# A change to a kernel

A Trainium2 kernel in raw Bass. Each change is traced through the code before it is run; then its result is given, and at the end why.

## The inputs

The reference program's inputs, by name, type and shape:

~~~text
L0_attn_hidden_state: float32 [1, 2048, 512]
L0_attn_Wq: float32 [512, 512]
L0_attn_bq: float32 [512]
L0_attn_Wk: float32 [512, 32]
L0_attn_bk: float32 [32]
L0_attn_Wv: float32 [512, 32]
L0_attn_bv: float32 [32]
L0_attn_Wo: float32 [512, 512]
L0_attn_bo: float32 [512]
L0_ffn_gate_weight: float32 [64, 512]
L0_ffn_w_gate: float32 [64, 512, 192]
L0_ffn_w_up: float32 [64, 512, 192]
L0_ffn_w_down: float32 [64, 192, 512]
~~~

## The kernel

This version passes the check below. Parts that the changes do not touch are left out, as marked.

~~~python
import concourse.bass as bass
from concourse import mybir
from contextlib import ExitStack
import math
class Tally:
    def __init__(self):
        self.base, self.n = 0, 0
    def up(self):
        self.n += 1
        return 1
    def now(self):
        return self.base + self.n
    def enter(self, trip, per_trip):
        self.start, self.per_trip = self.base + self.n, per_trip
        self.base, self.n = self.start + trip * per_trip, 0
    def leave(self, trips):
        assert self.n == self.per_trip, (self.n, self.per_trip)
        self.base, self.n = self.start + trips * self.per_trip, 0
def wait(eng, sem, value):
    if not isinstance(value, int) or value > 0:
        eng.wait_ge(sem, value)
def sandwich_block(nc, x, Wq, bq, Wk, bk, Wv, bv, Wo, bo, gate_w, w_gate, w_up, w_down, out):
    f32, f32r, i32 = mybir.dt.float32, mybir.dt.float32r, mybir.dt.int32
    u32, f16, bf16 = mybir.dt.uint32, mybir.dt.float16, mybir.dt.bfloat16
    ALU, ACT, AX = mybir.AluOpType, mybir.ActivationFunctionType, mybir.AxisListType
    ds = bass.ds
    P = 128
    S, HID = x.shape
    D = Wk.shape[1]
    HEADS = HID // D
    TT = S // P
    assert TT == HEADS
    KC = HID // P
    QB = 512
    NQB = S // QB
    NKT = S // P
    STEPS = NQB * NKT // 2
    SPB = NKT // 2
    STAT0, STATN = 3, 3
    NSTAT = TT * NQB
    PVLAG = 3
    STACK = 3 * D + 2
    SCALE = float(D) ** -0.5
    LIFT = 12 * math.log(2) / SCALE
    EPS = 1e-5
    LOWEST = -3.0e38
    E, _, INTER = w_gate.shape
    TOPK = 8
    CAP = S
    DUMMY = E * CAP
    MAXT = S * TOPK // P + E
    LEN = MAXT + 8
    RING = 4
    IH = INTER // 2
    q_hi_dram = nc.dram_tensor("q_hi_dram", (HID, S), f32, kind="Internal").ap()
    q_lo_dram = nc.dram_tensor("q_lo_dram", (HID, S), f32, kind="Internal").ap()
    xn_dram = nc.dram_tensor("xn_dram", (S + P, HID), f32, kind="Internal").ap()
    moe_dram = nc.dram_tensor("moe_dram", (S + P, HID), f32, kind="Internal").ap()
    slot_dram = nc.dram_tensor("slot_dram", (DUMMY + P, 2), i32, kind="Internal").ap()
    with ExitStack() as ctx:
        def sb(name, shape, dt=f32):
            return ctx.enter_context(nc.sbuf_tensor(name, shape, dt))
        def sem(name):
            return ctx.enter_context(nc.semaphore(name))
        ident = sb("ident", [P, P])
        ones = sb("ones", [P, P])
        before = sb("before", [P, P])
# ... lines 68 to 84 left out
        x_sb = sb("x_sb", [P, TT, HID])
        stats = sb("stats", [P, TT, 6])
        meanvar = sb("meanvar", [P, TT, 2])
        rstd = sb("rstd", [P, TT])
        xnT = sb("xnT", [P, KC, S])
        q_hi = sb("q_hi", [P, 2, QB], f32r)
        q_lo = sb("q_lo", [P, 2, QB], f32r)
        k_round = q_hi[0:3 * D, :, :]
        k_stack = sb("k_stack", [STACK, S], f32r)
        q_stack = sb("q_stack", [STACK, 2, S], f32r)
        v_parts = sb("v_parts", [P, NKT, 3 * D + 1], bf16)
        probs = sb("probs", [P, 4, 2 * QB])
        k_full, q_full, xn_sb = (probs[:, i, :].rearrange("p (a n) -> p a n", a=2) for i in range(3))
        k_full = k_full[0:3 * D, :, :]
        v_full, v_rest = (probs[:, 3, i * QB:(i + 1) * QB].rearrange("p (t d) -> p t d", d=D) for i in range(2))
        probs_hi = wq_sb[:, :, :].bitcast(f16)
        probs_lo = sb("probs_lo", [P, 4, 2 * QB], f16)
        part_max = sb("part_max", [P, TT, NQB])
        neg_max = sb("neg_max", [P, TT])
# ... lines 104 to 159 left out
        bank = [ctx.enter_context(nc.psum_tensor(f"bank{i}", [P, 512], f32)) for i in range(4, 8)]
        wide = [ctx.enter_context(nc.psum_tensor(f"wide{i}", [P, 1024], f32)) for i in range(2)]
# ... lines 162 to 171 left out
        q_stored = [sem("q_stored0"), sem("q_stored1")]
        q_in = [sem("q_in0"), sem("q_in1")]
        max_in = [sem("max_in0"), sem("max_in1")]
        scores_ready, probs_ready, hi_ready, lo_ready, lo_ready_pool, pv_done, o_ready, o_taken = map(
            sem, ("scores_ready", "probs_ready", "hi_ready", "lo_ready", "lo_ready_pool", "pv_done", "o_ready", "o_taken"))
        stat_ready, stat_taken, neg_max_ready, max_rows_ready = map(sem, ("stat_ready", "stat_taken", "neg_max_ready", "max_rows_ready"))
        side_ready, side_taken, side_taken_act = map(sem, ("side_ready", "side_taken", "side_taken_act"))
        head_out, proj_ready, x1_ready, ln2_ready, xn2_ready, xn2_stored, xn2T_ready, x1_kept = map(
            sem, ("head_out", "proj_ready", "x1_ready", "ln2_ready", "xn2_ready", "xn2_stored", "xn2T_ready", "x1_kept"))
        neg_top_ready, top_exp_ready, chosen_ready, chosen_added, slots_ready, slots_stored = map(
            sem, ("neg_top_ready", "top_exp_ready", "chosen_ready", "chosen_added", "slots_ready", "slots_stored"))
        list_psum, list_step, lists_ready = sem("list_psum"), sem("list_step"), sem("lists_ready")
        w_load = [sem(f"w_load{i}") for i in range(RING)]
        w_ready, tiles_done = sem("w_ready"), sem("tiles_done")
        slot_in = [sem(f"slot_in{i}") for i in range(4)]
        rows_got = [sem(f"rows_got{i}") for i in range(4)]
        rowsT_psum, rowsT_ready, in_done, silu_ready, act_ready, actT_psum, actT_ready, out_ready, rows_added = map(
            sem, ("rowsT_psum", "rowsT_ready", "in_done", "silu_ready", "act_ready", "actT_psum", "actT_ready", "out_ready", "rows_added"))
        experts_done, slots_kept, table_ready = sem("experts_done"), sem("slots_kept"), sem("table_ready")
        y_in = [sem(f"y_in{i}") for i in range(4)]
        y_stats, y_rstd, y_norm, y_sum, out_stored = map(sem, ("y_stats", "y_rstd", "y_norm", "y_sum", "out_stored"))
        block = ctx.enter_context(nc.Block())
        S_BUF = wide
        M_BUF = bank[0:2]
        O_BUF, SIDE = bank[2], bank[3]
        GU, TX, TH, DN = [wide[0][:, 0:512], wide[0][:, 512:1024]], [wide[1][:, 0:512], wide[1][:, 512:1024]], \
            bank[0], [bank[1], bank[2]]
        def side_use(h, j):
            return 5 * h - 3 + j if not (isinstance(h, int) and h == HEADS) else 5 * h - 4 + j
        def side_dve(h, j):
            return 4 * h - 2 + j if not (isinstance(h, int) and h == HEADS) else 4 * h - 3 + j
        def w_in_at(ring_slot, c):
            return w_in[:, ds(ring_slot * (KC * 2 * INTER) + c * 2 * INTER, 2 * INTER)]
        def load_expert(sp, e, r):
            dst = w_in[:, r * KC * 2 * INTER:(r + 1) * KC * 2 * INTER].rearrange("p (c g i) -> p c g i", c=KC, g=2)
            for g, w in enumerate((w_gate, w_up)):
                sp.dma_start(dst[:, :, g, :], w[ds(e * HID, HID), :].rearrange("(p c) i -> p c i", c=KC)).then_inc(w_load[r], 16)
            sp.dma_start(w_out[:, r * 2 * HID:(r + 1) * 2 * HID].rearrange("p (c n) -> p c n", c=2),
                         w_down[ds(e * INTER, INTER), :].rearrange("(p c) n -> p c n", c=2)).then_inc(w_load[r], 16)
        w_gate, w_up, w_down = (w.rearrange("e k n -> (e k) n") for w in (w_gate, w_up, w_down))
        @block.sync
        def _(sp):
            xt = x.rearrange("(t p) n -> p t n", p=P)
            for i in range(4):
                sp.dma_start(x_sb[:, 4 * i:4 * i + 4, :], xt[:, 4 * i:4 * i + 4, :]).then_inc(x_in[i], 16)
                if i == 0:
                    sp.dma_start(gate_sb[:, :], gate_w).then_inc(gate_in, 16)
            for j in range(3):
                sp.dma_start(wk_sb[:, :, j * D:(j + 1) * D], Wk.rearrange("(c p) n -> p c n", p=P)).then_inc(wk_in, 16)
                sp.dma_start(bk_sb[j * D:(j + 1) * D, :], bk.rearrange("(d o) -> d o", o=1)).then_inc(bias_in, 16)
            for g in range(KC):
                sp.dma_start(bq_sb[:, g:g + 1], bq[g * P:(g + 1) * P].rearrange("(p o) -> p o", o=1)).then_inc(bias_in, 16)
            sp.dma_start(bv_sb[:, :], bv.partition_broadcast(P)).then_inc(bias_in, 16)
            sp.dma_start(bo_sb[:, :], bo.partition_broadcast(P)).then_inc(bias_in, 16)
            sp.dma_start(wq_sb[:, :, :], Wq.rearrange("(c p) n -> p c n", p=P)).then_inc(wq_in, 16)
            sp.dma_start(wv_sb[:, :, :], Wv.rearrange("(c p) n -> p c n", p=P)).then_inc(wv_in, 16)
            sp.dma_start(wo_sb[:, :, :], Wo.rearrange("(c p) n -> p c n", p=P)).then_inc(wo_in, 16)
            for n in range(KC * NQB):
                g, b = divmod(n, NQB)
                sp.wait_ge(q_split, 2 * (n + 1))
                sp.dma_start(q_hi_dram[g * P:(g + 1) * P, b * QB:(b + 1) * QB], q_hi[:, n % 2, :].bitcast(f32)).then_inc(q_stored[n % 2], 16)
                sp.dma_start(q_lo_dram[g * P:(g + 1) * P, b * QB:(b + 1) * QB], q_lo[:, n % 2, :].bitcast(f32)).then_inc(q_stored[n % 2], 16)
            for par in range(2):
                sp.wait_ge(q_stored[par], 16 * KC * NQB)
            def load_q(h, par):
                for j, src in enumerate((q_hi_dram, q_lo_dram, q_hi_dram)):
                    sp.dma_start(q_stack[j * D:(j + 1) * D, par, :].bitcast(f32), src[ds(h * D, D), :]).then_inc(q_in[par], 16)
            def max_row(h, par):
                sp.wait_ge(max_rows_ready, h + 1)
                for j in range(2):
                    sp.dma_start(q_stack[3 * D + j:3 * D + j + 1, par, :].bitcast(f32),
                                 neg_max_rows[:, j, :].bitcast(f32)).then_inc(max_in[par], 16)
            load_q(0, 0)
            load_q(1, 1)
# ... lines 246 to 257 left out
            max_row(0, 0)
            def window(h, par, epilogue, maxima):
                if epilogue and maxima:
                    sp.wait_ge(scores_ready, 32 * h)
                    load_q(h + 1, 1 - par)
                if epilogue:
                    sp.wait_ge(xn2_ready, h)
                    sp.dma_start(xn_dram[ds((h - 1) * P, P), :], xn2[:, :]).then_inc(xn2_stored, 16)
                if maxima:
                    max_row(h + 1, 1 - par)
            window(0, 0, False, True)
            with sp.Fori(0, HEADS // 2 - 1) as i:
# ... lines 270 to 275 left out
            def announce(e_before_sem, value):
                sp.wait_ge(e_before_sem, value)
                sp.nop().then_inc(w_ready, 1)
            for r in range(RING - 1):
                announce(w_load[r], 48)
            with sp.Fori(1, E // RING) as j:
                for r in range(RING):
                    free_at = sp.value_load(cum_list[0:1, ds(4 * j + (r - RING), 1)], min_val=1, max_val=MAXT + 1)
                    sp.wait_ge(tiles_done, free_at)
                    load_expert(sp, 4 * j + r, r)
                    announce(w_load[(r - 1) % RING], 48 * (j + 1) if r else 48 * j)
            announce(w_load[RING - 1], 48 * (E // RING))
            sp.wait_ge(experts_done, 1)
# ... lines 289 to 297 left out
        def _(pool):
            own = Tally()
            def then(ins):
                ins.then_inc(pool_own, own.up())
                pool.wait_ge(pool_own, own.now())
# ... lines 303 to 308 left out
            then(pool.affine_select(out=upto[:, :], in_=ones[0:E, 0:E], compare_op=ALU.is_ge, fill=0.0, base=0,
                                    pattern=[[1, E]], channel_multiplier=-1))
            then(pool.memset(v_parts[:, :, 3 * D:3 * D + 1], 1.0))
            then(pool.memset(k_stack[3 * D:STACK, :].bitcast(f32), 1.0))
            then(pool.memset(zero8[:, :], 0.0))
# ... lines 314 to 330 left out
            for i in range(4):
# ... lines 332 to 335 left out
                pool.tensor_tensor(rstd[:, 4 * i:4 * i + 4], rstd[:, 4 * i:4 * i + 4], neg_half[:, :], ALU.pow).then_inc(ln_rstd, 1)
            def split(h, k):
                g = STEPS * h + k
                pool.wait_ge(hi_ready, g + 1)
                if not isinstance(g, int) or g >= 4:
                    pool.wait_ge(pv_done, g - 3)
                pool.tensor_tensor(probs_lo[:, k % 4, QB:2 * QB], probs[:, k % 4, QB:2 * QB], probs_hi[:, k % 4, QB:2 * QB],
                                   ALU.subtract).then_inc(lo_ready_pool, 1)
            def ep_first(h):
                e = h - 1
# ... lines 346 to 352 left out
                then(pool.tensor_scalar(ln_tmp[:, :], proj[:, :], mv1[:, 0:1], rs1[:, :], ALU.subtract, ALU.mult))
                if not isinstance(h, int) or h > 1:
                    pool.wait_ge(x1_kept, e)
                pool.tensor_tensor(x1[:, :], row, ln_tmp[:, :], ALU.add).then_inc(x1_ready, 1)
# ... lines 357 to 359 left out
            def ep_second(h):
                pool.wait_ge(ln2_ready, h)
                pool.nop(nofuse=True)
                then(pool.tensor_scalar(rs2[:, :], mv2[:, 1:2], EPS, None, ALU.add))
                pool.nop(nofuse=True)
                then(pool.tensor_tensor(rs2[:, :], rs2[:, :], neg_half[:, 0:1], ALU.pow))
                if not isinstance(h, int) or h > 1:
                    pool.wait_ge(xn2_stored, 16 * (h - 1))
                pool.nop(nofuse=True)
                pool.tensor_scalar(xn2[:, :], x1[:, :], mv2[:, 0:1], rs2[:, :], ALU.subtract, ALU.mult).then_inc(xn2_ready, 1)
            def store_slots(h, k):
                pool.wait_ge(slots_ready, h)
                pool.nop(nofuse=True)
                pool.indirect_dma_start(slot_dram[:, :], bass.IndirectOffsetOnAxis(ap=slot_i[:, k:k + 1], axis=0),
                                        payload[:, k, :], None).then_inc(slots_stored, 16)
            def window(h, epilogue, stores):
                for k in range(STEPS):
                    if k >= PVLAG - 1:
                        split(h, k - PVLAG + 1)
                    elif epilogue:
                        split(h - 1, k - PVLAG + 1 + STEPS)
                    if stores and k % 2 == 0 and k // 2 < TOPK:
                        store_slots(h - 1, k // 2)
                    if epilogue and k == 6:
                        ep_first(h)
                    if epilogue and k == 10:
                        ep_second(h)
# ... lines 387 to 406 left out
            def gather(q, s):
                r, turn = s % 4, q + s // 4
                t = 4 * q + s
                pool.wait_ge(slot_in[r], 16 * (turn + 1))
                if not isinstance(t, int) or t >= 4:
                    pool.wait_ge(rowsT_psum, t - 3)
                pool.nop(nofuse=True)
                pool.indirect_dma_start(rows_in[:, r, :], None, xn_dram[:, :],
                                        bass.IndirectOffsetOnAxis(ap=slots[:, r, 0:1], axis=0)).then_inc(rows_got[r], 16)
            def add_rows(q, s):
                t = 4 * q + s
                pool.wait_ge(out_ready, t + 1)
                wait(pool, rows_added, 16 * t)
                pool.nop(nofuse=True)
                pool.indirect_dma_start(moe_dram[:, :], bass.IndirectOffsetOnAxis(ap=kept[:, s, 0:1], axis=0),
                                        rows_out[:, s, :], None, compute_op=ALU.add).then_inc(rows_added, 16)
            for t in range(3):
                gather(0, t)
            def quad(q):
                for s in range(4):
                    gather(q, s + 3)
                    add_rows(q, s)
# ... lines 429 to 449 left out
        def _(dve):
            own = Tally()
            def then(ins):
                ins.then_inc(dve_own, own.up())
                dve.wait_ge(dve_own, own.now())
            for t in range(TT):
                if t % 4 == 0:
                    dve.wait_ge(x_in[t // 4], 16)
                dve.nop(nofuse=True)
                dve.bn_stats(stats[:, t, :], x_sb[:, t, :]).then_inc(dve_own, own.up())
            dve.wait_ge(dve_own, own.now())
            for t in range(TT):
                dve.nop(nofuse=True)
                dve.bn_aggr(meanvar[:, t, :], stats[:, t, :]).then_inc(ln_stats, 1)
            dve.wait_ge(gateT_psum, 1)
            dve.tensor_copy(gate_t[:, :, :], SIDE[:, 0:KC * E].rearrange("p (c e) -> p c e", c=KC)).then_inc(gateT_ready, 1)
# ... lines 466 to 471 left out
            for b in range(NQB):
                blk = slice(b * QB, (b + 1) * QB)
                dve.wait_ge(k_copied, b + 1)
                dve.tensor_copy(k_stack[0:2 * D, blk], k_full[0:2 * D, b % 2, :]).then_inc(k_ready, 1)
# ... lines 476 to 478 left out
            dve.wait_ge(v_psum, 1)
            then(dve.tensor_tensor(v_full[:, :, :], O_BUF[:, :].rearrange("p (t d) -> p t d", d=D),
                                   bv_sb[:, :].unsqueeze(1).broadcast_to([P, NKT, D]), ALU.add))
            vp = v_parts[:, :, 0:3 * D].rearrange("p t (d j) -> p t d j", j=3)
            then(dve.tensor_copy(vp[:, :, :, 0], v_full[:, :, :]))
            then(dve.tensor_tensor(v_rest[:, :, :], v_full[:, :, :], vp[:, :, :, 0], ALU.subtract))
            then(dve.tensor_copy(vp[:, :, :, 1], v_rest[:, :, :]))
            dve.tensor_tensor(vp[:, :, :, 2], v_rest[:, :, :], vp[:, :, :, 1], ALU.subtract).then_inc(v_ready, 1)
            for n in range(KC * NQB):
# ... lines 488 to 492 left out
                dve.tensor_tensor(q_lo[:, n % 2, :], q_full[:, n % 2, :], q_hi[:, n % 2, :].bitcast(f32),
                                  ALU.subtract).then_inc(q_split, 1)
            def take_stat(h, m):
                dve.wait_ge(stat_ready, NSTAT * h + m + 1)
                dve.reduce_max(part_max[:, m // NQB, m % NQB:m % NQB + 1], M_BUF[m % 2][:, :], AX.X).then_inc(stat_taken, 1)
            def reduce_stats(h):
                dve.wait_ge(stat_taken, NSTAT * (h + 1))
                dve.tensor_reduce(neg_max[:, :], part_max[:, :, :], AX.X, ALU.max, negate=True).then_inc(neg_max_ready, 1)
            def take_max_rows(h, use):
                dve.wait_ge(side_ready, use)
                if not isinstance(h, int) or h > 0:
                    dve.wait_ge(scores_ready, STEPS * (h - 1) + 1)
                then(dve.tensor_scalar(neg_max_rows[:, 0, :], SIDE[0:TT, 0:P], LIFT, None, ALU.add))
                dve.scalar_tensor_tensor(neg_max_rows[:, 1, :], SIDE[0:TT, 0:P], LIFT, neg_max_rows[:, 0, :].bitcast(f32),
                                         ALU.add, ALU.subtract).then_inc(max_rows_ready, 1)
                dve.wait_ge(max_rows_ready, h + 1)
                dve.nop(nofuse=True).then_inc(side_taken, 1)
            def take_output(h, par, b):
                dve.wait_ge(pv_done, STEPS * h + SPB * (b + 1))
                o = O_BUF[:, 0:4 * (3 * D + 1)].rearrange("p (c d) -> p c d", c=4)
                dve.reciprocal(r_sum[:, b % 2, :], o[:, :, 3 * D]).then_inc(dve_own, own.up())
                dve.tensor_reduce(o_sum[:, b % 2, :, :], o[:, :, 0:3 * D].rearrange("p c (d j) -> p c d j", j=3),
                                  AX.X, ALU.add).then_inc(o_taken, 1)
                dve.wait_ge(o_taken, NQB * h + b + 1)
                dve.wait_ge(dve_own, own.now())
                dve.tensor_tensor(heads_t[:, par, :, :, b], o_sum[:, b % 2, :, :],
                                  r_sum[:, b % 2, :].unsqueeze(2).broadcast_to([P, 4, D]), ALU.mult).then_inc(o_ready, 1)
            def split(h, k):
                g = STEPS * h + k
                dve.wait_ge(hi_ready, g + 1)
                if not isinstance(g, int) or g >= 4:
                    dve.wait_ge(pv_done, g - 3)
                dve.tensor_tensor(probs_lo[:, k % 4, 0:QB], probs[:, k % 4, 0:QB], probs_hi[:, k % 4, 0:QB],
                                  ALU.subtract).then_inc(lo_ready, 1)
            def ep_project(h):
                dve.wait_ge(side_ready, side_use(h, 0) + 1)
                if not isinstance(h, int) or h > 1:
                    dve.wait_ge(x1_ready, h - 1)
                dve.tensor_tensor(proj[:, :], SIDE[:, :], bo_sb[:, :], ALU.add).then_inc(side_taken, 1)
                dve.wait_ge(side_taken, side_dve(h, 0) + 1)
                dve.nop(nofuse=True)
                then(dve.bn_stats(st1[:, :], proj[:, :]))
                dve.nop(nofuse=True)
                dve.bn_aggr(mv1[:, :], st1[:, :]).then_inc(proj_ready, 1)
            def ep_stats(h):
                dve.wait_ge(x1_ready, h)
                dve.nop(nofuse=True)
                then(dve.bn_stats(st2[:, :], x1[:, :]))
                if not isinstance(h, int) or h > 1:
                    dve.wait_ge(xn2_ready, h - 1)
                dve.nop(nofuse=True)
                dve.bn_aggr(mv2[:, :], st2[:, :]).then_inc(ln2_ready, 1)
# ... lines 545 to 556 left out
                dve.tensor_tensor(chosen[:, :], struck[:, :], logits[:, :], ALU.not_equal).then_inc(chosen_ready, 1)
            def ep_place(h):
                dve.wait_ge(side_ready, side_use(h, 3) + 1)
                dve.tensor_tensor(place[:, :], SIDE[:, 0:E], expert_base[:, :], ALU.add).then_inc(side_taken, 1)
                dve.tensor_tensor(chosen_sum[:, :], chosen_sum[:, :], chosen[:, :], ALU.add).then_inc(chosen_added, 1)
                dve.wait_ge(side_taken, side_dve(h, 2) + 1)
                for k in range(TOPK):
                    dve.scalar_tensor_tensor(junk[:, :], expert_iota[:, :], top_idxf[:, k:k + 1], place[:, :],
                                             ALU.is_equal, ALU.mult, accum_out=slot_f[:, k:k + 1]).then_inc(dve_own, own.up())
                    if k < TOPK - 1:
                        dve.wait_ge(dve_own, own.now())
            def ep_slots(h):
                dve.wait_ge(dve_own, own.now())
                dve.wait_ge(top_exp_ready, h)
                then(dve.reciprocal(top_rsum[:, :], top_sum[:, :]))
                if not isinstance(h, int) or h > 1:
                    dve.wait_ge(slots_stored, 16 * TOPK * (h - 1))
                dve.tensor_copy(slot_i[:, :], slot_f[:, :]).then_inc(dve_own, own.up())
                dve.tensor_scalar(payload[:, :, 0], zero8[:, :], token_id[:, :], None, ALU.add).then_inc(dve_own, own.up())
                then(dve.tensor_scalar(payload[:, :, :].bitcast(f32)[:, :, 1], top_exp[:, :], top_rsum[:, :], None, ALU.mult))
                dve.tensor_scalar(token_id[:, :], token_id[:, :], float(P), None, ALU.add).then_inc(slots_ready, 1)
                dve.wait_ge(slots_ready, h)
            def window(h, par, epilogue, maxima):
                for k in range(STEPS):
                    if maxima:
                        for m in range(STATN * (k - STAT0), min(STATN * (k - STAT0 + 1), NSTAT)):
                            if m >= 0:
                                take_stat(h + 1, m)
                    if k >= PVLAG - 1:
                        split(h, k - PVLAG + 1)
                    elif epilogue:
                        split(h - 1, k - PVLAG + 1 + STEPS)
                    if k % SPB == PVLAG:
                        if k > SPB:
                            take_output(h, par, k // SPB - 1)
                        elif epilogue:
                            take_output(h - 1, 1 - par, NQB - 1)
                    if epilogue and k == 5:
                        ep_project(h)
                    if epilogue and k == 9:
                        ep_stats(h)
                    if epilogue and k == 16:
                        ep_choose(h)
                    if epilogue and k == 20:
                        ep_place(h)
                    if epilogue and k == 23:
                        ep_slots(h)
                    if maxima and k == 25:
                        reduce_stats(h + 1)
                    if maxima and k == 27:
                        take_max_rows(h + 1, side_use(h, 4) + 1)
            dve.wait_ge(consts_ready, 1)
            for m in range(NSTAT):
                take_stat(0, m)
            reduce_stats(0)
            take_max_rows(0, 1)
            window(0, 0, False, True)
            with dve.Fori(0, HEADS // 2 - 1) as i:
                own.enter(i, 2 * (NQB + 1 + 1 + 4 + TOPK + 4 + 1))
                window(2 * i + 1, 1, True, True)
                window(2 * i + 2, 0, True, True)
            own.leave(HEADS // 2 - 1)
            window(HEADS - 1, 1, True, False)
            for k in range(STEPS - PVLAG + 1, STEPS):
                split(HEADS - 1, k)
            take_output(HEADS - 1, 1, NQB - 1)
            ep_project(HEADS)
            ep_stats(HEADS)
            ep_choose(HEADS)
            ep_place(HEADS)
            ep_slots(HEADS)
            def step(ins):
                ins.then_inc(list_step, 1)
            dve.wait_ge(list_psum, 1)
# ... lines 631 to 642 left out
            then(dve.scalar_tensor_tensor(row_b[:, :], e_row, float(CAP // P), row_a[:, :], ALU.mult, ALU.add))
            then(dve.tensor_scalar(start_list[:, :], row_b[:, :], float(DUMMY // P), float(P), ALU.min, ALU.mult))
            then(dve.tensor_scalar(ring_tmp[:, :], e_row, float(E - 1), None, ALU.min))
            then(dve.tensor_scalar(weight_list[:, :], ring_tmp[:, :], 1.0, None, ALU.add))
            then(dve.tensor_scalar(ring_list[:, :], ring_tmp[:, :], RING - 1, None, ALU.bitwise_and))
            dve.nop().then_inc(lists_ready, 1)
            def activate(q, s):
                t = 4 * q + s
                dve.wait_ge(silu_ready, t + 1)
                if not isinstance(t, int) or t >= 4:
                    dve.wait_ge(rows_added, 16 * (t - 3))
                dve.tensor_copy(kept[:, s % 4, :], slots[:, s % 4, :]).then_inc(slots_kept, 1)
                dve.wait_ge(slots_kept, t + 1)
                wait(dve, actT_psum, t - 1)
                dve.tensor_tensor(act[:, s % 2, :], silu[:, s % 2, :], GU[s % 2][:, INTER:2 * INTER], ALU.mult).then_inc(act_ready, 1)
            nq = dve.value_load(quads[0:1, 0:1], min_val=E // 4, max_val=MAXT // 4)
            activate(0, 0)
            def quad(q):
                for s in range(4):
                    t = 4 * q + s
                    dve.wait_ge(actT_psum, t + 1)
                    wait(dve, tiles_done, t)
                    dve.tensor_copy(act_t[:, s % 2, :, :], TH[0:IH, 0:2 * P].rearrange("p (c n) -> p c n", c=2)).then_inc(actT_ready, 1)
                    activate(q, s + 1)
                    dve.wait_ge(tiles_done, t + 2)
                    dve.tensor_scalar(rows_out[:, s, :], DN[s % 2][:, :], kept[:, s, :].bitcast(f32)[:, 1:2], None,
                                      ALU.mult).then_inc(out_ready, 1)
# ... lines 670 to 672 left out
            for t in range(TT):
                if t % 4 == 0:
                    dve.wait_ge(y_in[t // 4], 16)
                dve.nop(nofuse=True)
                dve.bn_stats(stats[:, t, :], y_sb[:, t, :]).then_inc(dve_own, own.up())
                dve.wait_ge(dve_own, own.now())
                dve.nop(nofuse=True)
                dve.bn_aggr(meanvar[:, t, :], stats[:, t, :]).then_inc(y_stats, 1)
            for t in range(TT):
                if t % 4 == 0:
# ... lines 683 to 686 left out
        def _(act_):
# ... lines 688 to 701 left out
            def take_transposes(h):
                act_.wait_ge(side_ready, side_use(h, 1) + 1)
                act_.copy(xn2T[:, :, :], SIDE[:, :].rearrange("p (c n) -> p c n", c=KC)).then_inc(side_taken_act, 1)
            def top_weights(h):
                act_.wait_ge(neg_top_ready, h)
                act_.activation(top_exp[:, :], top_val[:, :], ACT.Exp, bias=neg_top[:, :], accum_out=top_sum[:, :]).then_inc(top_exp_ready, 1)
            def cast(h, k):
                g = STEPS * h + k
                act_.wait_ge(probs_ready, g + 1)
                act_.copy(probs_hi[:, k % 4, :], probs[:, k % 4, :]).then_inc(hi_ready, 1)
            def window(h, epilogue):
                for k in range(STEPS):
                    g = STEPS * h + k
                    act_.wait_ge(scores_ready, g + 1)
                    if not isinstance(g, int) or g >= 4:
                        act_.wait_ge(pv_done, g - 3)
                    act_.activation(probs[:, k % 4, :], S_BUF[k % 2][:, :], ACT.Exp, scale=SCALE).then_inc(probs_ready, 1)
                    if k:
                        cast(h, k - 1)
                    elif epilogue:
                        cast(h - 1, STEPS - 1)
                    if epilogue and k == 14:
                        take_transposes(h)
                    if epilogue and k == 18:
                        top_weights(h)
            window(0, False)
# ... lines 728 to 730 left out
            window(HEADS - 1, True)
            cast(HEADS - 1, STEPS - 1)
            take_transposes(HEADS)
            top_weights(HEADS)
            act_.wait_ge(lists_ready, 1)
            def take_rows(q, s):
                t = 4 * q + s
                act_.wait_ge(rowsT_psum, t + 1)
                wait(act_, in_done, t - 1)
                act_.copy(rows_t[:, s % 2, :, :], TX[s % 2].rearrange("p (c n) -> p c n", c=KC)).then_inc(rowsT_ready, 1)
            def silu_half(q, s):
                t = 4 * q + s
                act_.wait_ge(in_done, t + 1)
                wait(act_, act_ready, t - 1)
                act_.activation(silu[:, s % 2, :], GU[s % 2][:, 0:INTER], ACT.Silu).then_inc(silu_ready, 1)
            def load_slots(q, s):
                t = 4 * q + s
                first = act_.value_load(start_list[0:1, ds(t, 1)], min_val=0, max_val=DUMMY)
                wait(act_, act_ready, t - 3)
                act_.dma_start(slots[:, s % 4, :], slot_dram[ds(first, P), :]).then_inc(slot_in[s % 4], 16)
# ... lines 751 to 757 left out
            def quad(q):
                for s in range(4):
                    load_slots(q, s + 4)
                    silu_half(q, s + 1)
                    take_rows(q, s + 2)
# ... lines 763 to 766 left out
        def _(pe):
            pe.wait_ge(consts_ready, 1)
            pe.wait_ge(gate_in, 16)
            for c in range(KC):
                last = pe.transpose(SIDE[:, c * E:(c + 1) * E], gate_sb[:, c * P:(c + 1) * P], ident[0:E, 0:E])
            last.then_inc(gateT_psum, 1)
            for t in range(TT):
                pe.wait_ge(xn_ready, t + 1)
                wait(pe, xnT_ready, t - 1)
                for c in range(KC):
                    last = pe.transpose(S_BUF[t % 2][:, c * P:(c + 1) * P], xn_sb[:, t % 2, c * P:(c + 1) * P], ident[:, :])
                last.then_inc(xnT_psum, 1)
            pe.wait_ge(wk_in, 48)
            pe.wait_ge(xnT_ready, TT)
            for b in range(NQB):
                wait(pe, k_copied, b - 1)
                for c in range(KC):
                    last = pe.matmul(M_BUF[b % 2][0:3 * D, :], wk_sb[:, c, :], xnT[:, c, b * QB:(b + 1) * QB], start=c == 0, stop=c == KC - 1)
                last.then_inc(k_psum, 1)
            pe.wait_ge(wv_in, 16)
            for t in range(NKT):
                for c in range(KC):
                    last = pe.matmul(O_BUF[:, t * D:(t + 1) * D], xnT[:, c, t * P:(t + 1) * P], wv_sb[:, c, :], start=c == 0, stop=c == KC - 1)
            last.then_inc(v_psum, 1)
            pe.wait_ge(wq_in, 16)
            for n in range(KC * NQB):
                g, b = divmod(n, NQB)
                if n < 2:
                    pe.wait_ge(k_copied, NQB - 1 + n)
                else:
                    pe.wait_ge(q_copied, n - 1)
                for c in range(KC):
                    last = pe.matmul(M_BUF[n % 2][:, :], wq_sb[:, c, g * P:(g + 1) * P], xnT[:, c, b * QB:(b + 1) * QB], start=c == 0, stop=c == KC - 1)
                last.then_inc(q_psum, 1)
            pe.wait_ge(k_ready, 2 * NQB)
            pe.wait_ge(q_copied, KC * NQB)
            def stat(h, par, m):
                qt, kb = divmod(m, NQB)
                if not isinstance(h, int) or NSTAT * h + m >= 2:
                    pe.wait_ge(stat_taken, NSTAT * h + m - 1)
                pe.matmul(M_BUF[m % 2][:, :], q_stack[0:3 * D, par, qt * P:(qt + 1) * P], k_stack[0:3 * D, kb * QB:(kb + 1) * QB],
                          start=True, stop=True).then_inc(stat_ready, 1)
            def max_rows(h):
                pe.wait_ge(neg_max_ready, h + 1)
                if isinstance(h, int) and h < 2:
                    wait(pe, side_taken, h)
                else:
                    pe.wait_ge(side_taken, side_dve(h - 1, 3))
                pe.transpose(SIDE[0:TT, 0:P], neg_max[:, :], ident[:, :]).then_inc(side_ready, 1)
            def score(h, par, k):
                g, (b, c) = STEPS * h + k, divmod(k, SPB)
                if k == 0:
                    pe.wait_ge(max_in[par], (h + 2 - par) * 16)
                if not isinstance(g, int) or g >= 2:
                    pe.wait_ge(probs_ready, g - 1)
                for j in range(2):
                    kt = 2 * c + j
                    last = pe.matmul(S_BUF[k % 2][:, j * QB:(j + 1) * QB], k_stack[:, kt * P:(kt + 1) * P],
                                     q_stack[:, par, b * QB:(b + 1) * QB], start=True, stop=True)
                last.then_inc(scores_ready, 1)
            def combine(h, k):
                g, (b, c) = STEPS * h + k, divmod(k, SPB)
                pe.wait_ge(lo_ready, g + 1)
                pe.wait_ge(lo_ready_pool, g + 1)
                if c == 0 and (not isinstance(g, int) or g):
                    pe.wait_ge(o_taken, NQB * h + b)
                W = 3 * D + 1
                for j in range(2):
                    for qt in range(4):
                        for part in (probs_hi, probs_lo):
                            last = pe.matmul(O_BUF[:, qt * W:(qt + 1) * W],
                                             part[:, k % 4, j * QB + qt * P:j * QB + (qt + 1) * P], v_parts[:, 2 * c + j, :],
                                             start=(c == 0 and j == 0 and qt == 0 and part is probs_hi),
                                             stop=(c == SPB - 1 and j == 1 and qt == 3 and part is probs_lo),
                                             skip_group_check=True)
                last.then_inc(pv_done, 1)
            def ep_project(h, par):
                pe.wait_ge(o_ready, NQB * h)
                pe.wait_ge(side_taken, side_dve(h, 0))
                for c in range(4):
                    last = pe.matmul(SIDE[:, :], heads_t[:, par, c, :, :].rearrange("p d b -> p (d b)"), wo_sb[:, c, :], start=c == 0, stop=c == 3)
                last.then_inc(side_ready, 1)
            def ep_transpose(h):
                pe.wait_ge(xn2_ready, h)
                pe.wait_ge(side_taken, side_dve(h, 0) + 1)
                for c in range(KC):
                    last = pe.transpose(SIDE[:, c * P:(c + 1) * P], xn2[:, c * P:(c + 1) * P], ident[:, :])
                last.then_inc(side_ready, 1)
            def ep_logits(h):
                pe.wait_ge(side_taken_act, h)
                for c in range(KC):
                    last = pe.matmul(SIDE[:, 0:E], xn2T[:, c, :], gate_t[:, c, :], start=c == 0, stop=c == KC - 1)
                last.then_inc(side_ready, 1)
            def ep_places(h):
                pe.wait_ge(chosen_ready, h)
                pe.wait_ge(side_taken, side_dve(h, 1) + 1)
                if not isinstance(h, int) or h > 1:
                    pe.wait_ge(chosen_added, h - 1)
                pe.matmul(SIDE[:, 0:E], before[:, :], chosen[:, :], start=True, stop=False)
                pe.matmul(SIDE[:, 0:E], ones[:, :], chosen_sum[:, :], start=False, stop=True).then_inc(side_ready, 1)
            def window(h, par, epilogue, maxima):
                for k in range(STEPS):
                    if k + 1 < STEPS:
                        score(h, par, k + 1)
                    elif maxima:
                        score(h + 1, 1 - par, 0)
                    if maxima:
                        if k == STAT0:
                            pe.wait_ge(q_in[1 - par], 24 * (h + 1 + 1 + par))
                        for m in range(STATN * (k - STAT0), min(STATN * (k - STAT0 + 1), NSTAT)):
                            if m >= 0:
                                stat(h + 1, 1 - par, m)
                    if epilogue and k == 5:
                        ep_project(h, 1 - par)
                    if epilogue and k == 14:
                        ep_transpose(h)
                    if epilogue and k == 16:
                        ep_logits(h)
                    if epilogue and k == 20:
                        ep_places(h)
                    if maxima and k == 27:
                        max_rows(h + 1)
                    if k >= PVLAG:
                        combine(h, k - PVLAG)
                    elif epilogue:
                        combine(h - 1, k - PVLAG + STEPS)
            pe.wait_ge(q_in[0], 48)
            for m in range(NSTAT):
                stat(0, 0, m)
            pe.wait_ge(gateT_ready, 1)
            max_rows(0)
            pe.wait_ge(v_ready, 1)
            pe.wait_ge(wo_in, 16)
            score(0, 0, 0)
            window(0, 0, False, True)
            with pe.Fori(0, HEADS // 2 - 1) as i:
                window(2 * i + 1, 1, True, True)
                window(2 * i + 2, 0, True, True)
            window(HEADS - 1, 1, True, False)
            for k in range(STEPS - PVLAG, STEPS):
                combine(HEADS - 1, k)
            ep_project(HEADS, 1)
            ep_transpose(HEADS)
            ep_logits(HEADS)
            ep_places(HEADS)
            pe.wait_ge(chosen_added, HEADS)
            pe.wait_ge(side_taken, side_dve(HEADS, 2) + 1)
            pe.matmul(SIDE[0:E, 0:1], chosen_sum[:, :], ones[:, 0:1], start=True, stop=True).then_inc(list_psum, 1)
            pe.wait_ge(list_step, 1)
            pe.matmul(SIDE[0:E, 0:1], upto[:, :], tiles_f[:, :], start=True, stop=True)
            pe.matmul(SIDE[0:1, E:2 * E], tiles_f[:, :], upto[:, :], start=True, stop=True).then_inc(list_psum, 1)
            pe.wait_ge(list_step, 2)
            pe.matmul(SIDE[0:1, 0:LEN], ones[0:E, 0:1], ended[:, :], start=True, stop=True)
            pe.matmul(SIDE[0:1, LEN:2 * LEN], tiles_f[:, :], ended[:, :], start=True, stop=True).then_inc(list_psum, 1)
            pe.wait_ge(lists_ready, 1)
            pe.nop().then_inc(tiles_done, 1)
            def transpose_rows(q, s):
                t, turn = 4 * q + s, q + s // 4
                pe.wait_ge(rows_got[s % 4], 16 * (turn + 1))
                wait(pe, rowsT_ready, t - 1)
                for c in range(KC):
                    last = pe.transpose(TX[s % 2][:, c * P:(c + 1) * P],
                                        rows_in[:, s % 4, :].rearrange("p (n c) -> p c n", c=KC)[:, c, :], ident[:, :])
                last.then_inc(rowsT_psum, 1)
            ring_of = {}
            def gate_and_up(q, s):
                t = 4 * q + s
                loads = pe.value_load(weight_list[0:1, ds(t, 1)], min_val=1, max_val=E)
                ring_of[s % 4] = pe.value_load(ring_list[0:1, ds(t, 1)], min_val=0, max_val=RING - 1)
                pe.wait_ge(w_ready, loads)
                pe.wait_ge(rowsT_ready, t + 1)
                wait(pe, act_ready, t - 1)
                for c in range(KC):
                    last = pe.matmul(GU[s % 2][:, 0:2 * INTER], rows_t[:, s % 2, c, :], w_in_at(ring_of[s % 4], c), start=c == 0, stop=c == KC - 1)
                last.then_inc(in_done, 1)
            def transpose_act(q, s):
                t = 4 * q + s
                pe.wait_ge(act_ready, t + 1)
                wait(pe, actT_ready, t)
                for c in range(2):
                    last = pe.transpose(TH[0:IH, c * P:(c + 1) * P],
                                        act[:, s % 2, :].rearrange("p (n c) -> p c n", c=2)[:, c, :], ident[:, :])
                last.then_inc(actT_psum, 1)
            def down(q, s):
                t = 4 * q + s
                ring = pe.value_load(ring_list[0:1, ds(t, 1)], min_val=0, max_val=RING - 1)
                pe.wait_ge(actT_ready, t + 1)
                wait(pe, out_ready, t - 1)
                for c in range(2):
                    last = pe.matmul(DN[s % 2][:, :], act_t[:, s % 2, c, :], w_out[:, ds(ring * (2 * HID) + c * HID, HID)], start=c == 0, stop=c == 1)
                last.then_inc(tiles_done, 1)
            nq = pe.value_load(quads[0:1, 0:1], min_val=E // 4, max_val=MAXT // 4)
            transpose_rows(0, 0)
            gate_and_up(0, 0)
            transpose_rows(0, 1)
            def quad(q):
                for s in range(4):
                    gate_and_up(q, s + 1)
                    transpose_act(q, s)
                    transpose_rows(q, s + 2)
                    down(q, s)
# ... lines 968 to 970 left out
_INS = ['L0_attn_hidden_state', 'L0_attn_Wq', 'L0_attn_bq', 'L0_attn_Wk', 'L0_attn_bk', 'L0_attn_Wv', 'L0_attn_bv',
        'L0_attn_Wo', 'L0_attn_bo', 'L0_ffn_gate_weight', 'L0_ffn_w_gate', 'L0_ffn_w_up', 'L0_ffn_w_down']
def kernel(**inputs):
# ... lines 974 to 978 left out
    for name in _INS:
# ... lines 980 to 983 left out
        args.append(nc.dram_tensor(f"in_{name}", a.shape, mybir.dt.float32, kind="ExternalInput").ap())
    shape = arrays['in_L0_attn_hidden_state'].shape
    args.append(nc.dram_tensor("out_dram", shape, mybir.dt.float32, kind="ExternalOutput").ap())
    sandwich_block(nc, *args)
    return run(nc, [arrays], core_ids=[0]).results[0]["out_dram"].reshape(1, *shape)
~~~

## The check

Each version is built for the chip and then run in the instruction-level simulator with its race detector on. The run must end, and the outputs must be finite and agree with the reference within bounds. A version can fail by a data race, a semaphore race, a deadlock, NaN or inf, wrong values, a read of memory that it has not written, or a refusal by the build. The simulator fills memory that was never written with NaN and refuses most reads of bytes that still belong to an earlier tile. The race detector takes semaphore waits and drains, with what follows from them, as order. Queue order serves between TensorE's matmuls and transposes, except in the row-tile case below; on another engine it does not order a compute instruction's write after an earlier compute instruction's read, whatever the distance. It also counts as data races, when nothing orders them, two engines on one PSUM bank and 32-partition quadrant, reads included; two matmuls from different row tiles of one tiling mode into one bank and quadrant; and two Pool instructions in which different Q7 cores both read or both write the same 16 partitions, the cores being counted from each operand's start partition. A wait on an engine's compute instruction covers its earlier compute instructions. Most reads of SBUF or PSUM bytes last written under another tensor's name are refused, padding included.

## Change 1, to the kernel above

~~~diff
--- before.py
+++ after.py
@@ -36,7 +36,7 @@
     NKT = S // P
     STEPS = NQB * NKT // 2
     SPB = NKT // 2
-    STAT0, STATN = 3, 3
+    STAT0, STAT1 = 2, 27
     NSTAT = TT * NQB
     PVLAG = 3
     STACK = 3 * D + 2
@@ -200,6 +200,11 @@
             return 5 * h - 3 + j if not (isinstance(h, int) and h == HEADS) else 5 * h - 4 + j
         def side_dve(h, j):
             return 4 * h - 2 + j if not (isinstance(h, int) and h == HEADS) else 4 * h - 3 + j
+        def stats_of(k):
+            if not STAT0 <= k < STAT1:
+                return []
+            n = STAT1 - STAT0
+            return list(range((k - STAT0) * NSTAT // n, (k - STAT0 + 1) * NSTAT // n))
         def w_in_at(ring_slot, c):
             return w_in[:, ds(ring_slot * (KC * 2 * INTER) + c * 2 * INTER, 2 * INTER)]
         def load_expert(sp, e, r):
@@ -578,14 +583,15 @@
                 dve.wait_ge(slots_ready, h)
             def window(h, par, epilogue, maxima):
                 for k in range(STEPS):
-                    if maxima:
-                        for m in range(STATN * (k - STAT0), min(STATN * (k - STAT0 + 1), NSTAT)):
-                            if m >= 0:
-                                take_stat(h + 1, m)
+                    stats = stats_of(k) if maxima else []
+                    for m in stats[:2]:
+                        take_stat(h + 1, m)
                     if k >= PVLAG - 1:
                         split(h, k - PVLAG + 1)
                     elif epilogue:
                         split(h - 1, k - PVLAG + 1 + STEPS)
+                    for m in stats[2:]:
+                        take_stat(h + 1, m)
                     if k % SPB == PVLAG:
                         if k > SPB:
                             take_output(h, par, k // SPB - 1)
@@ -601,9 +607,9 @@
                         ep_place(h)
                     if epilogue and k == 23:
                         ep_slots(h)
-                    if maxima and k == 25:
+                    if maxima and k == 27:
                         reduce_stats(h + 1)
-                    if maxima and k == 27:
+                    if maxima and k == 28:
                         take_max_rows(h + 1, side_use(h, 4) + 1)
             dve.wait_ge(consts_ready, 1)
             for m in range(NSTAT):
@@ -824,22 +830,21 @@
                     last = pe.matmul(S_BUF[k % 2][:, j * QB:(j + 1) * QB], k_stack[:, kt * P:(kt + 1) * P],
                                      q_stack[:, par, b * QB:(b + 1) * QB], start=True, stop=True)
                 last.then_inc(scores_ready, 1)
-            def combine(h, k):
+            def combine(h, k, j):
                 g, (b, c) = STEPS * h + k, divmod(k, SPB)
-                pe.wait_ge(lo_ready, g + 1)
-                pe.wait_ge(lo_ready_pool, g + 1)
-                if c == 0 and (not isinstance(g, int) or g):
+                pe.wait_ge(lo_ready if j == 0 else lo_ready_pool, g + 1)
+                if c == 0 and j == 0 and (not isinstance(g, int) or g):
                     pe.wait_ge(o_taken, NQB * h + b)
                 W = 3 * D + 1
-                for j in range(2):
-                    for qt in range(4):
-                        for part in (probs_hi, probs_lo):
-                            last = pe.matmul(O_BUF[:, qt * W:(qt + 1) * W],
-                                             part[:, k % 4, j * QB + qt * P:j * QB + (qt + 1) * P], v_parts[:, 2 * c + j, :],
-                                             start=(c == 0 and j == 0 and qt == 0 and part is probs_hi),
-                                             stop=(c == SPB - 1 and j == 1 and qt == 3 and part is probs_lo),
-                                             skip_group_check=True)
-                last.then_inc(pv_done, 1)
+                for qt in range(4):
+                    for part in (probs_hi, probs_lo):
+                        last = pe.matmul(O_BUF[:, qt * W:(qt + 1) * W],
+                                         part[:, k % 4, j * QB + qt * P:j * QB + (qt + 1) * P], v_parts[:, 2 * c + j, :],
+                                         start=(c == 0 and j == 0 and qt == 0 and part is probs_hi),
+                                         stop=(c == SPB - 1 and j == 1 and qt == 3 and part is probs_lo),
+                                         skip_group_check=True)
+                if j == 1:
+                    last.then_inc(pv_done, 1)
             def ep_project(h, par):
                 pe.wait_ge(o_ready, NQB * h)
                 pe.wait_ge(side_taken, side_dve(h, 0))
@@ -866,16 +871,17 @@
                 pe.matmul(SIDE[:, 0:E], ones[:, :], chosen_sum[:, :], start=False, stop=True).then_inc(side_ready, 1)
             def window(h, par, epilogue, maxima):
                 for k in range(STEPS):
+                    if maxima and k == STAT0:
+                        pe.wait_ge(q_in[1 - par], 24 * (h + 1 + 1 + par))
+                    stats = stats_of(k) if maxima else []
+                    for m in stats[:1]:
+                        stat(h + 1, 1 - par, m)
                     if k + 1 < STEPS:
                         score(h, par, k + 1)
                     elif maxima:
                         score(h + 1, 1 - par, 0)
-                    if maxima:
-                        if k == STAT0:
-                            pe.wait_ge(q_in[1 - par], 24 * (h + 1 + 1 + par))
-                        for m in range(STATN * (k - STAT0), min(STATN * (k - STAT0 + 1), NSTAT)):
-                            if m >= 0:
-                                stat(h + 1, 1 - par, m)
+                    for m in stats[1:2]:
+                        stat(h + 1, 1 - par, m)
                     if epilogue and k == 5:
                         ep_project(h, 1 - par)
                     if epilogue and k == 14:
@@ -884,12 +890,16 @@
                         ep_logits(h)
                     if epilogue and k == 20:
                         ep_places(h)
-                    if maxima and k == 27:
+                    for half in range(2):
+                        if k >= PVLAG:
+                            combine(h, k - PVLAG, half)
+                        elif epilogue:
+                            combine(h - 1, k - PVLAG + STEPS, half)
+                        if half == 0:
+                            for m in stats[2:]:
+                                stat(h + 1, 1 - par, m)
+                    if maxima and k == 28:
                         max_rows(h + 1)
-                    if k >= PVLAG:
-                        combine(h, k - PVLAG)
-                    elif epilogue:
-                        combine(h - 1, k - PVLAG + STEPS)
             pe.wait_ge(q_in[0], 48)
             for m in range(NSTAT):
                 stat(0, 0, m)
@@ -904,7 +914,8 @@
                 window(2 * i + 2, 0, True, True)
             window(HEADS - 1, 1, True, False)
             for k in range(STEPS - PVLAG, STEPS):
-                combine(HEADS - 1, k)
+                combine(HEADS - 1, k, 0)
+                combine(HEADS - 1, k, 1)
             ep_project(HEADS, 1)
             ep_transpose(HEADS)
             ep_logits(HEADS)
~~~

### Trace

1. The diff, hunk by hunk.
   - Constants: `STATN` goes, `STAT0` becomes 2 and `STAT1 = 27` is new.
   - `stats_of(k)` is new: it lists the stat indices of step k.
   - DVE `window`: the first two stats are taken before `split`, the rest after `split` but before `take_output`. This touches `M_BUF`, `part_max`, `stat_ready` and `stat_taken`.
   - DVE `window`: `reduce_stats` moves from 25 to 27, `take_max_rows` from 27 to 28 (`neg_max`, `neg_max_rows`, SIDE).
   - PE `combine` takes a half `j`. Half 0 waits `lo_ready` and, at c == 0, `o_taken`. Half 1 waits `lo_ready_pool` and increments `pv_done`.
   - PE `window`: the `q_in` wait moves to the head of step 2; stat 0 goes before `score`, stat 1 after it, and any third between the halves of `combine`; `max_rows` goes to step 28 after `combine`.
   - Tail: both halves are called for the last three steps.

2. Sizes. `x1` rows and `SIDE[:, :]` are 512 wide, so HID = 512 and KC = 4. With TT == HEADS, S/128 = 512/D. `v_full` and `O_BUF[:, :]` viewed with d=D over NKT tiles give NKT·D = 512, the same relation. `3 * D` must fit the partitions and `4*(3D+1)` one bank, and `q_hi[0:3 * D]` suits D = 32. Then S = 2048, HEADS = 16, NQB = 4, NKT = 16, STEPS = 32, SPB = 8 and NSTAT = 64. This also agrees with `max_in` and `scores_ready, 32 * h`, where 32 is STEPS.

3. Coverage of `stats_of`, with n = 25. k=2 gives 0·64//25=0 to 64//25=2: [0,1]. k=3 gives 2 to 5: [2,3,4]. k=11 gives 576//25=23 to 640//25=25: [23,24]. k=19 gives 1088//25=43 to 1152//25=46: [43,44,45]. k=26 gives 61 to 64: [61,62,63]. Every index appears once and in order on both engines. The local name `stats` in `window` hides the SBUF tensor only inside that function, which does not use the tensor. That closes.

4. Are the halves of `combine` safe on operands? Half 0 reads `probs_hi` and `probs_lo` columns 0:512. DVE's `split` waited `hi_ready, g + 1` before it raised `lo_ready`, so one wait covers both. Half 1 reads columns 512:1024, written by Pool before `lo_ready_pool`. `start` is true only at c=0, j=0, qt=0, `probs_hi`, so the bits of the bank are cleared once per group. The Trainium skill's PSUM page says that later matmuls onto clear bits overwrite and onto set bits add. A stat matmul between the halves goes to `M_BUF`, another bank, so `O_BUF` keeps its bits. `pv_done` rises once per step, on the last matmul of half 1, and matmuls complete in program order. No fault here.

5. Is the earlier `q_in` wait enough? In window 0, k=2 waits `q_in[1]` for 24·(0+1+1+0) = 48, which `load_q(1, 1)` alone supplies with three DMAs of 16. The stats of k=2 come after it. This closes.

6. Does the two-bank handshake on `M_BUF` advance? Stat m waits for stat m−2 to be taken. At k=3 PE's stat 4 needs stat 2 taken, and DVE takes stats 2 and 3 before its `split`. Stat 45 at k=19 needs stat 43 taken, which again comes before `split`. The banks alternate properly: m=45 uses bank 1, and stat 43 was its last user. No stall follows from this handshake by itself.

7. Does `split` on DVE advance? At k=19 it is `split(0, 17)`: it needs `hi_ready` 18, from `cast(0, 17)` in ACT step 18, which follows exp 18, which needs `scores_ready` 19. PE issued `score(18)` at step 17. It also needs `pv_done` 14, that is `combine(13)` at PE step 16. Both exist before PE step 19.

8. Now `o_taken` against the third stat. In window 0, PE step 19 runs: stat 43, `score(20)`, stat 44, then `combine(0, 16, 0)`. Here `divmod(16, 8)` gives b=2, c=0, so `pe.wait_ge(o_taken, NQB * h + b)` waits for 2. Only after it come the matmuls of half 0, then `for m in stats[2:]`, stat 45.

9. Who raises `o_taken` to 2? Only `take_output`. `take_output(0, 0, 0)` at DVE step 11 gives 1. `take_output(0, 0, 1)` belongs to step 19, since 19 % 8 == 3 and 19//8−1 = 1. On DVE step 19 the order is: take 43, take 44, `split(0, 17)`, `for m in stats[2:]` take 45, then `take_output`. `take_stat(1, 45)` waits `stat_ready` for 64+45+1 = 110.

10. Can `stat_ready` reach 110 otherwise? The initial stats give 64 and stats 0 to 44 of head 1 give 45, total 109. The 110th is stat 45, on PE behind the wait of step 8. DVE is behind `stat_ready` 110 and cannot reach the reduce that makes `o_taken` 2. Each engine's stream runs its waits in order, so this is a closed cycle on every schedule.

11. Do earlier block starts escape? At k=3 of window 0, `combine(0, 0, 0)` has g = 0 and skips the wait. At k=11 the list has only [23,24], so PE waits for `o_taken` 1 with no third stat owed, and DVE reaches `take_output`. The cycle is therefore first met at k=19 of window 0. With h ≥ 1, k=3 would have the same shape: stat 4 against `o_taken` 4h.

12. Remaining moves. `reduce_stats` at 27 comes after stat 63 at step 26. `max_rows` at PE 28 follows it and precedes `take_max_rows` at DVE 28; DVE's `split(26)` before it needs `hi_ready` 27 and `pv_done` 23. PE `max_rows` comes before step 29, and `score(h+1, 0)` at step 31 waits `max_in`, which follows. These orders hold but lie beyond the stall.

13. Weighing. No unordered access was found before k=19: operands, banks and counts are covered by the lines quoted. The certain fault is the cycle between `combine(0, 16, 0)` waiting for `o_taken` 2 and `take_stat(1, 45)` waiting for `stat_ready` 110. The forecast is a deadlock in the first attention window.

Verdict before the run: it deadlocks (chance of passing: 2 in 100).

### Result

The version deadlocked.

~~~text
DeadlockException: Deadlock detected!
simulate(): machine quiescent with 45 timeline(s) still parked — deadlock:
  core 0 I-161: parked on SemWait { wait: SyncWait { sync_type: semaphore, id: 149, ant_name: Some("max_rows_ready"), wait_mode: sem_ge_imm, wait_value: Some(2), wait_reg: None }, receive_overhead_ns: 0 }
  core 0 I-2048: parked on SemWait { wait: SyncWait { sync_type: semaphore, id: 146, ant_name: Some("stat_ready"), wait_mode: sem_ge_imm, wait_value: Some(110), wait_reg: None }, receive_overhead_ns: 7 }
  core 0 I-4037: parked on SemWait { wait: SyncWait { sync_type: semaphore, id: 143, ant_name: Some("pv_done"), wait_mode: sem_ge_imm, wait_value: Some(17), wait_reg: None }, receive_overhead_ns: 8 }
  core 0 I-531: parked on SemWait { wait: SyncWait { sync_type: semaphore, id: 140, ant_name: Some("hi_ready"), wait_mode: sem_ge_imm, wait_value: Some(20), wait_reg: None }, receive_overhead_ns: 8 }
  core 0 I-5887: parked on SemWait { wait: SyncWait { sync_type: semaphore, id: 145, ant_name: Some("o_taken"), wait_mode: sem_ge_imm, wait_value: Some(2), wait_reg: None }, receive_overhead_ns: 29 }
[cut]
~~~

## Trying a fix

Steps 8 to 10 found this: I-5887 is `combine(0, 16, 0)` parked on `o_taken` 2, I-2048 is `take_stat(1, 45)` parked on `stat_ready` 110. DVE must run `take_output` before the third stat; that also covers step 3 of later heads and keeps PE's interleaving.

~~~diff
--- before.py
+++ after.py
@@ -591,6 +591,4 @@
                     elif epilogue:
                         split(h - 1, k - PVLAG + 1 + STEPS)
-                    for m in stats[2:]:
-                        take_stat(h + 1, m)
                     if k % SPB == PVLAG:
                         if k > SPB:
@@ -598,4 +596,6 @@
                         elif epilogue:
                             take_output(h - 1, 1 - par, NQB - 1)
+                    for m in stats[2:]:
+                        take_stat(h + 1, m)
                     if epilogue and k == 5:
                         ep_project(h)
~~~

At step 19 `take_output(0, 0, 1)` needs `pv_done` 16, from `combine(0, 15, 1)` at PE step 18, so `o_taken` reaches 2 and PE issues stat 45. At step 3 of a later head, `pv_done` 32h comes from PE step 2. The order of stats and the `dve_own` counts stay the same. The remaining risk is a fault behind the stall, in the later `max_rows` or in left-out lines; the printed waits cover both heads of that path. Chance of passing: 90 in 100.

The patched version passed the check.

The pass confirms that `take_output` before the third stat ends the cycle; it was not run on a chip. The patch cures the fault. It gives up the place of `stats[2:]` before `take_output`: at steps 3 and 19 the third stat now waits behind the output reduce. "DVE must run `take_output` before the third stat" is true only while TensorE keeps that stat behind `combine(..., 0)`; issuing it earlier there would also serve. The left-out lines stay unread.

## Why change 1 failed

The deciding rule comes from the code: each engine meets its waits in program order, so an increment that stands behind a wait cannot serve what must end that wait.

The kernel before the change issued every stat of a step before `combine`, so nothing VectorE awaited ahead of `take_output` lay behind TensorE's wait.

A chip would hang too (not run); the Trainium skill's page on debugging hangs names unsatisfiable semaphore waits as a cause.

The trace in hindsight. The forecast was right, and by the real cause. Steps 8 to 10 decided it, and the parked values are the ones they name. Step 11 holds on both counts: k = 11 escapes, and k = 3 with h ≥ 1 has the same shape. The failing run stopped before it could reach the latter; the patched version's order removes it as well. Step 2 inferred the sizes; its appeal to `max_in` supports nothing about STEPS, but the printed 110, 2 and 17 fit NSTAT = 64 and SPB = 8. Step 4 is loose on one operand: Pool writes only the `probs_lo` columns 512:1024. ScalarE writes those of `probs_hi`, and `lo_ready_pool` covers them because Pool's `split` waited for `hi_ready`. Steps 4, 5 and 12 found no further fault, which agrees with the pass of the patched version. The trace named no second fault.

To carry over. When work is moved behind a wait on one engine, list what the partner engine must receive from that work before it reaches the increment that ends the wait. Do this for every wait that the work now stands behind, also one that applies only at some steps, as here at c == 0 with a third stat in the list.
